# Order of the Scalar engine's work at the first head of each attention step, with tidying of wait values on the Tensor engine and of the head schedule on the Vector engine

A Trainium2 kernel in raw Bass, reviewed for correctness before it was run.

## The reference

~~~python
import numpy as np
import jax
import jax.numpy as jnp
def _softmax(x, axis=-1):
    return jax.nn.softmax(x, axis=axis)
def _gelu(x):
    return jax.nn.gelu(x, approximate=True)
def _silu(x):
    return jax.nn.silu(x)
def _sigmoid(x):
    return jax.nn.sigmoid(x)
def _layernorm(x, axis=-1, eps=1e-05):
    m = jnp.mean(x, axis=axis, keepdims=True)
    v = jnp.var(x, axis=axis, keepdims=True)
    return (x - m) / jnp.sqrt(v + eps)
def _scatter_add(tgt, idx, src, axis=0):
    return tgt.at[idx].add(src)
def _segment_sum(src, seg, n):
    return jax.ops.segment_sum(src, seg, n)
kernel_name = 'mk_decoder_postln_d1_seqx_r4_7d43ac'
def setup_inputs(seed: int=0):
    np.random.seed(seed)
    _w = jnp.asarray
    def _rec_inputs():
        import jax
        import jax.numpy as jnp
        _rk = jax.random.key(seed)
        x = -0.0002928 + 1 * jax.random.normal(jax.random.fold_in(_rk, 1), (32, 256, 256), jnp.float32)
        _lenS = 256 - jax.random.randint(jax.random.fold_in(_rk, 7), (32,), 0, max(1, 256 // 4) + 1, jnp.int32)
        _lenS2 = 256 - jax.random.randint(jax.random.fold_in(_rk, 8), (32,), 0, max(1, 256 // 4) + 1, jnp.int32)
        _ctx_1024P = jax.random.normal(jax.random.fold_in(_rk, 11), (32, 16, 256), jnp.float32)
        _ctx_1024c = jax.random.dirichlet(jax.random.fold_in(_rk, 511), 0.3 * jnp.ones((16,), jnp.float32), (32, 256))
        _ctx_1024t = jnp.einsum('bsk,bkd->bsd', _ctx_1024c, _ctx_1024P)
        _ctx_1024t = _ctx_1024t * jax.lax.rsqrt(jnp.mean(jnp.square(_ctx_1024t)) + 1e-12) * 0.953939
        ctx_1024 = -1.39393e-06 + 0.999914 * (_ctx_1024t + 0.3 * jax.random.normal(jax.random.fold_in(_rk, 611), (32, 256, 256), jnp.float32))
        _validS = jnp.arange(256)[None, :] < _lenS[:, None]
        _validS2 = jnp.arange(256)[None, :] < _lenS2[:, None]
        _causal = jnp.tril(jnp.ones((256, 256), dtype=bool))
        mask_BxSxS2_bf0 = jnp.logical_not(jnp.ones((32, 256, 256), dtype=bool))
        return (x, ctx_1024, mask_BxSxS2_bf0)
    x, ctx_1024, mask_BxSxS2_bf0 = _rec_inputs()
    def _L0_attn_setup():
        import jax, jax.numpy as jnp
        import numpy as np
        L, B, D = (1024, 4, 256)
        key = jax.random.key(seed)
        k1, k2, k3, k4 = jax.random.split(key, 4)
        return {'x': jax.random.normal(k1, (L, B, D), dtype=jnp.float32), 'lmlg': jax.random.normal(k2, (D,), dtype=jnp.float32), 'theta': jax.random.normal(k3, (D,), dtype=jnp.float32), 'last_conv_init': jax.random.normal(k4, (D,), dtype=jnp.float32)}
    _L0_attn_all = _L0_attn_setup()
    _L0_attn_in = {k: v for k, v in _L0_attn_all.items() if k in ('lmlg', 'theta', 'last_conv_init')}
    del _L0_attn_all
    def _L0_xattn_setup():
        import jax, jax.numpy as jnp
        import numpy as np
        H = 16
        C = 256
        EPS = 1e-05
        key = jax.random.key(seed)
        ks = jax.random.split(key, 10)
        B, T = (2, 512)
        s = 0.02
        return {'Q': jax.random.normal(ks[0], (B, T, C), jnp.float32), 'K': jax.random.normal(ks[1], (B, T, C), jnp.float32), 'V': jax.random.normal(ks[2], (B, T, C), jnp.float32), 'key_pad_masks': jnp.zeros((B, T, T), jnp.bool_), 'query_pad_masks': jnp.zeros((B, T, T), jnp.bool_), 'Wq': jax.random.normal(ks[3], (C, C), jnp.float32) * s, 'bq': jnp.zeros((C,), jnp.float32), 'Wk': jax.random.normal(ks[4], (C, C), jnp.float32) * s, 'bk': jnp.zeros((C,), jnp.float32), 'Wv': jax.random.normal(ks[5], (C, C), jnp.float32) * s, 'bv': jnp.zeros((C,), jnp.float32), 'ln_g': jnp.ones((C,), jnp.float32), 'ln_b': jnp.zeros((C,), jnp.float32)}
    _L0_xattn_all = _L0_xattn_setup()
    _L0_xattn_in = {k: v for k, v in _L0_xattn_all.items() if k in ('Wq', 'bq', 'Wk', 'bk', 'Wv', 'bv', 'ln_g', 'ln_b')}
    del _L0_xattn_all
    def _L0_ffn_setup():
        import jax, jax.numpy as jnp
        import numpy as np
        EPS = 1e-06
        N_EXPERTS = 8
        def _rms_norm(x, scale, eps=EPS):
            mean_sq = jnp.mean(x.astype(jnp.float32) ** 2, axis=-1, keepdims=True)
            s = scale.astype(jnp.float32) * jax.lax.rsqrt(mean_sq + eps)
            return x * s.astype(x.dtype)
        def _dist2(x, y):
            nx = jnp.sum(x ** 2, axis=-1)[..., :, None]
            ny = jnp.sum(y ** 2, axis=-1)[..., None, :]
            return nx + ny - 2.0 * (x @ y.T)
        key = jax.random.key(seed)
        ks = jax.random.split(key, 5)
        dim, hidden, E = (256, 512, N_EXPERTS)
        x = jax.random.normal(ks[0], (4, 512, dim), dtype=jnp.float32)
        scale = jnp.ones((dim,), dtype=jnp.float32)
        centroids = jax.random.normal(ks[1], (E, dim), dtype=jnp.float32)
        up_w = jax.random.normal(ks[2], (E, dim, hidden * 2), dtype=jnp.float32) * dim ** (-0.5)
        down_w = jax.random.normal(ks[3], (E, hidden, dim), dtype=jnp.float32) * hidden ** (-0.5)
        return {'x': x, 'scale': scale, 'centroids': centroids, 'up_w': up_w, 'down_w': down_w}
    _L0_ffn_all = _L0_ffn_setup()
    _L0_ffn_in = {k: v for k, v in _L0_ffn_all.items() if k in ('scale', 'centroids', 'up_w', 'down_w')}
    del _L0_ffn_all
    return {'x': x, 'ctx_1024': ctx_1024, 'mask_BxSxS2_bf0': mask_BxSxS2_bf0, 'L0_attn_lmlg': _L0_attn_in['lmlg'], 'L0_attn_theta': _L0_attn_in['theta'], 'L0_attn_last_conv_init': _L0_attn_in['last_conv_init'], 'L0_xattn_Wq': _L0_xattn_in['Wq'], 'L0_xattn_bq': _L0_xattn_in['bq'], 'L0_xattn_Wk': _L0_xattn_in['Wk'], 'L0_xattn_bk': _L0_xattn_in['bk'], 'L0_xattn_Wv': _L0_xattn_in['Wv'], 'L0_xattn_bv': _L0_xattn_in['bv'], 'L0_xattn_ln_g': _L0_xattn_in['ln_g'], 'L0_xattn_ln_b': _L0_xattn_in['ln_b'], 'L0_ffn_scale': _L0_ffn_in['scale'], 'L0_ffn_centroids': _L0_ffn_in['centroids'], 'L0_ffn_up_w': _L0_ffn_in['up_w'], 'L0_ffn_down_w': _L0_ffn_in['down_w']}
def reference(x, ctx_1024, mask_BxSxS2_bf0, L0_attn_lmlg, L0_attn_theta, L0_attn_last_conv_init, L0_xattn_Wq, L0_xattn_bq, L0_xattn_Wk, L0_xattn_bk, L0_xattn_Wv, L0_xattn_bv, L0_xattn_ln_g, L0_xattn_ln_b, L0_ffn_scale, L0_ffn_centroids, L0_ffn_up_w, L0_ffn_down_w):
    import jax
    import jax.numpy as jnp
    def _L0_attn_ref(x, lmlg, theta, last_conv_init):
        import jax, jax.numpy as jnp
        import numpy as np
        L, B, D = (1024, 4, 256)
        seq_len, batch, dim = x.shape
        gamma = jnp.exp(-jnp.exp(lmlg))
        c = gamma * jnp.exp(1j * theta)
        n = jnp.arange(seq_len)[:, None]
        filt = c[None, :] ** n
        filt_fft = jnp.fft.fft(filt, n=2 * seq_len, axis=0)
        x_fft = jnp.fft.fft(x, n=2 * seq_len, axis=0)
        conv_filter_x = jnp.fft.ifft(filt_fft[:, None, :] * x_fft, axis=0)[:seq_len]
        last_conv = jax.lax.stop_gradient(jnp.broadcast_to(last_conv_init.astype(conv_filter_x.dtype), (batch, dim)))
        conv_with_past = conv_filter_x + last_conv[None, :, :] * filt[:, None, :] * c[None, None, :]
        return conv_with_past.real * x
    def _L0_xattn_ref(Q, K, V, key_pad_masks, query_pad_masks, Wq, bq, Wk, bk, Wv, bv, ln_g, ln_b):
        import jax, jax.numpy as jnp
        import numpy as np
        H = 16
        C = 256
        EPS = 1e-05
        Qp = jax.nn.relu(Q @ Wq + bq)
        Kp = jax.nn.relu(K @ Wk + bk)
        Vp = jax.nn.relu(V @ Wv + bv)
        B, T, _ = Qp.shape
        dh = C // H
        q = Qp.reshape(B, T, H, dh)
        k = Kp.reshape(B, T, H, dh)
        v = Vp.reshape(B, T, H, dh)
        scores = jnp.einsum('bqhd,bkhd->bhqk', q, k) / dh ** 0.5
        probs = jax.nn.softmax(scores, axis=-1)
        out = jnp.einsum('bhqk,bkhd->bqhd', probs, v).reshape(B, T, C)
        out = out + Qp
        mean = jnp.mean(out, axis=-1, keepdims=True)
        var = jnp.var(out, axis=-1, keepdims=True)
        return ln_g * (out - mean) / jnp.sqrt(var + EPS) + ln_b
    def _L0_ffn_ref(x, scale, centroids, up_w, down_w):
        import jax, jax.numpy as jnp
        import numpy as np
        EPS = 1e-06
        N_EXPERTS = 8
        def _rms_norm(x, scale, eps=EPS):
            mean_sq = jnp.mean(x.astype(jnp.float32) ** 2, axis=-1, keepdims=True)
            s = scale.astype(jnp.float32) * jax.lax.rsqrt(mean_sq + eps)
            return x * s.astype(x.dtype)
        def _dist2(x, y):
            nx = jnp.sum(x ** 2, axis=-1)[..., :, None]
            ny = jnp.sum(y ** 2, axis=-1)[..., None, :]
            return nx + ny - 2.0 * (x @ y.T)
        skip = x
        xn = _rms_norm(x, scale)
        ids = jnp.argmin(_dist2(xn, centroids), axis=-1)
        out = jnp.zeros_like(x)
        for e in range(N_EXPERTS):
            h = jnp.einsum('bsd,dh->bsh', xn, up_w[e])
            a, g = jnp.split(h, 2, axis=-1)
            y = jnp.einsum('bsh,hd->bsd', a * jax.nn.silu(g), down_w[e])
            out = jnp.where((ids == e)[..., None], y, out)
        return out + skip
    x = _layernorm(x + _L0_attn_ref(x, L0_attn_lmlg, L0_attn_theta, L0_attn_last_conv_init), axis=-1)
    x = _layernorm(x + _L0_xattn_ref(x, ctx_1024, ctx_1024, mask_BxSxS2_bf0, mask_BxSxS2_bf0, L0_xattn_Wq, L0_xattn_bq, L0_xattn_Wk, L0_xattn_bk, L0_xattn_Wv, L0_xattn_bv, L0_xattn_ln_g, L0_xattn_ln_b), axis=-1)
    x = _layernorm(x + _L0_ffn_ref(x, L0_ffn_scale, L0_ffn_centroids, L0_ffn_up_w, L0_ffn_down_w), axis=-1)
    return x
_drawn_inputs = setup_inputs
def setup_inputs(seed=0):
    import zlib
    import numpy as np
    out = dict(_drawn_inputs(seed))
    spreads = {'L0_xattn_bq': (0.0, 0.1),
     'L0_xattn_bk': (0.0, 0.1),
     'L0_xattn_bv': (0.0, 0.1),
     'L0_xattn_ln_g': (1.0, 0.2),
     'L0_xattn_ln_b': (0.0, 0.1),
     'L0_ffn_scale': (1.0, 0.2)}
    factors = {}
    for name, (base, spread) in spreads.items():
        noise = np.random.default_rng([zlib.crc32(name.encode()), seed]).standard_normal(out[name].shape)
        drawn = base * np.exp(spread * noise) if base else spread * noise
        out[name] = jnp.asarray(drawn.astype(out[name].dtype))
    for name, factor in factors.items():
        out[name] = (out[name] * factor).astype(out[name].dtype)
    return out
~~~

## The kernel before

This version passed the check below.

Parts that the change does not touch are left out, as marked.

~~~python
import numpy as np
import concourse.bass as bass
from concourse import mybir
from contextlib import ExitStack
F32 = mybir.dt.float32
F32R = mybir.dt.float32r
BF16 = mybir.dt.bfloat16
U32 = mybir.dt.uint32
I32 = mybir.dt.int32
ALU = mybir.AluOpType
ACT = mybir.ActivationFunctionType
AX = mybir.AxisListType
P = 128
SEQ, TOK, C = 32, 256, 256
NCH = C // P
NTC = TOK // P
H = 16
DH = C // H
HPC = H // NCH
E, HID = 8, 512
HCH = HID // P
UPW, DNW = NCH * 2 * HID, HCH * C
LN_EPS, RMS_EPS = 1e-5, 1e-6
ROWW = C + 2
CAP = SEQ * TOK + P
PAD = E * CAP
NTILES = SEQ * TOK // P + E - 1
SETUP_DVE = 15
UP_STEPS = (-2, -1, 0, 1, 2, 3, SEQ - 1, SEQ)
UNROLL = 8
NOID = 1 << 20
STACK = 3 * DH
AUG = STACK + 2
TWO_PI_A = 6.28125
TWO_PI_B = float(np.float32(2 * np.pi - TWO_PI_A))
TWO_PI_C = float(np.float32(2 * np.pi - TWO_PI_A - TWO_PI_B))
ROUND = 1.5 * 2 ** 23
class Item:
# ... lines 39 to 45 left out
    def mod(self, m):
        return self.k % m
    def times(self, c, j=0):
        return self.i * (UNROLL * c) + (self.k * c + j) if self.runtime else self.k * c + j
    def uses(self, m):
# ... lines 51 to 53 left out
def build(nc, x, ctx_in, lmlg, theta, last_conv, Wq, bq, Wk, bk, Wv, bv, ln_g, ln_b, ffn_scale, centroids, up_w, down_w, out):
    stack = ExitStack()
    with stack:
        def sb(name, shape, dt=F32):
            return stack.enter_context(nc.sbuf_tensor(name, shape, dt))
        def bank(name, scope=stack):
            return scope.enter_context(nc.psum_tensor(name, [P, 512], F32))
        def sem(name):
            return stack.enter_context(nc.semaphore(name))
        q_dram = nc.dram_tensor("q_pieces", (2, NCH, 2, P, TOK), F32)
        k_dram = nc.dram_tensor("k_pieces", (2, NCH, 2, P, TOK), F32)
        m_dram = nc.dram_tensor("neg_max", (2, 2, 2, HPC, TOK), F32)
        buckets = nc.dram_tensor("buckets", (PAD + P, ROWW), F32)
# ... lines 67 to 77 left out
        def sb1(name, shape, dt=F32):
            return phase1.enter_context(nc.sbuf_tensor(name, shape, dt))
        with phase1:
# ... lines 81 to 105 left out
            x1 = sb1("x1", [P, 4, NTC, C])
            x1T = sb1("x1T", [P, NCH, TOK])
            ctT = sb1("ctT", [P, NCH, TOK])
            q32 = sb1("q32", [P, NCH, TOK])
# ... lines 110 to 115 left out
            VW = DH + 1
# ... lines 117 to 156 left out
            names = """angles_in params setup_pool setup_dve setup_act setup_pe pads ups ident_ok
                x_in0 x_in1 ctx_in0 ctx_in1 conv u_ok ln1 rstd1 x1_ok x1T_pe x1T_ok ctT_pe ctT_ok
                q_pe q_ok k_pe k_ok q_cut k_cut v_pe v_ok q_out0 q_out1 k_out0 k_out1 stack0 stack1 s_pe max_ok
                negT neg_hi neg_ok neg_out neg_in0 neg_in1 t_pe exp_ok pv o_ev x_pe o_ok qn_pe qn_ok oq_ok lnx rstdx
                x1b_ok y_ok ln2 rstd2 x2_ok ms_ok rms xn_ok nx_ok xnT_pe xnT_ok dist_pe pick rank_pe slot_ok
                id_ok scat0 scat1 pool_waits sp_waits dve_waits"""
# ... lines 163 to 165 left out
            def wait(eng, name, item, per=1, j=None):
                if not item.runtime and item.k >= SEQ:
                    item, j = Item(0, SEQ - 1), per
                wait_value(eng, name, item.times(per, per if j is None else j))
            def wait_value(eng, name, v):
                sm = s[name] if isinstance(name, str) else name
# ... lines 172 to 203 left out
            def _(sp):
                def load_x(item):
# ... lines 206 to 208 left out
                    wait(sp, "u_ok", item - 2)
                    sp.dma_start(xt[:, p], x_v[:, bass.ds(item.times(NTC), NTC), :]).then_inc(x_in[p], 16)
                def load_context(item):
                    if not active(item):
                        return
                    p = item.mod(2)
                    wait(sp, "ctT_pe", item - 2)
                    sp.dma_start(ct[:, p], c_v[:, bass.ds(item.times(NTC), NTC), :]).then_inc(ctx_in_s[p], 16)
                def write_neg(item, half):
                    if not active(item):
# ... lines 219 to 300 left out
            def _(pool):
# ... lines 302 to 374 left out
                def step(t):
# ... lines 376 to 381 left out
                    if active(a):
                        wait(pool, "x1_ok", a, 2)
                        wait(pool, "x1T_pe", a)
                        g.tensor_tensor(x1[:, a.mod(4)], x1[:, a.mod(4)], b_bc[:, :].unsqueeze(1).to_broadcast([P, NTC, C]),
                                        ALU.add).then_inc(s["x1b_ok"], 1)
                    cut(n, q32[:, :, :], q_hi, q_lo, "q_ok", "q_cut", q_out)
                    conv_products(t + 3, 1)
                    if not first:
                        rstd(t + 2, "ln1", 4, mv1, rs1, "rstd1")
                    conv_sum(t + 3, 0)
                    cut(n, k32[:, :, :], k_hi, k_lo, "k_ok", "k_cut", k_out)
                    conv_sum(t + 3, 1)
                    rstd(a, "lnx", 4, mvx, rsx, "rstdx")
                    if active(b):
                        p = b.mod(2)
                        wait(pool, "slot_ok", b, 7)
                        wait(pool, "id_ok", b, 2)
                        for c in range(NTC):
                            g.indirect_dma_start(out=buckets[:, :], out_offset=bass.IndirectOffsetOnAxis(ap=slot[:, p, c:c + 1], axis=0),
                                                 in_=row[:, p, c, :], in_offset=None, bounds_check=PAD - 1,
                                                 oob_is_err=False).then_inc(scat[p], 16)
                    conv_input(t + 3)
                    rstd(a, "ln2", 4, mv2, rs2, "rstd2")
                conv_products(Item(0, 0), 0)
                conv_products(Item(0, 0), 1)
                conv_sum(Item(0, 0), 0)
                conv_sum(Item(0, 0), 1)
                conv_input(Item(0, 0))
                steps(pool, step)
            @block.scalar
            def _(act):
                a_ = nc.scalar
                act.wait_ge(s["angles_in"], 2 * 16)
                a_.activation(lm_t, lm_t, ACT.Exp).then_inc(s["setup_act"], 1)
                act.wait_ge(s["setup_act"], 1)
                a_.activation(decay_re[:, :], lm_t, ACT.Exp, scale=-1.0).then_inc(s["setup_act"], 1)
                act.wait_ge(s["setup_dve"], 8)
                a_.activation(trig[:, 0], angle, ACT.Sin).then_inc(s["setup_act"], 1)
                a_.activation(trig[:, 1], angle2, ACT.Sin).then_inc(s["setup_act"], 1)
                def neg_upper(item, half, b):
                    wait(act, "negT", item, 2, half + 1)
                    wait_value(act, "neg_out", item.times(32, 16 * half))
                    a_.activation(nm_pieces[:, 0], M_ps[b][0:HPC, 0:TOK], ACT.Copy).then_inc(s["neg_hi"], 1)
                def copy_sums(item, pair):
                    wait(act, "pv", item, 4, 2 * pair + 2)
                    if pair == 0:
                        wait(act, "x_pe", item - 1, 2)
                    a_.activation(oT[:, 2 * pair:2 * pair + 2, :].rearrange("p g t -> p (g t)"), O_ps[:, :], ACT.Copy).then_inc(s["o_ev"], 1)
                def step(t):
                    prv, n, a, b = t - 1, t + 1, t - 2, t - 3
                    for h in range(H):
                        if active(prv):
                            wait(act, "t_pe", prv, H, h + 1)
                            if h % 4 == 0:
                                used = prv.times(4, h // 4 - 1) if h >= 8 else (prv - 1).times(4, h // 4 + 3)
                                wait_value(act, "pv", used)
                            a_.activation(probs[:, h % 8].rearrange("p k t -> p (k t)"), T_ps[h % 2][:, :], ACT.Exp,
                                          scale=DH ** -0.5).then_inc(s["exp_ok"], 1)
                        if h == 0:
                            if active(b):
                                wait(act, "x2_ok", b, 2)
                                wait(act, "rms", b - 1, 2, 1)
                                wait(act, "nx_ok", b - 1, 2)
                                for c in range(NTC):
                                    if c:
                                        wait(act, "ms_ok", b, 2, 1)
                                    a_.activation(junk[:, :], row[:, b.mod(2), c, 0:C], ACT.Square,
                                                  accum_out=ms[:, 0, c:c + 1]).then_inc(s["ms_ok"], 1)
                            if active(n):
                                wait(act, "x1T_pe", n)
                                wait(act, "q_pe", n - 1, 2)
                                a_.activation(x1T[:, :, :].rearrange("p o t -> p (o t)"), M_ps[0][:, :], ACT.Copy).then_inc(s["x1T_ok"], 1)
                        if h == 14 and active(n):
                            wait(act, "qn_pe", n)
                            wait(act, "oq_ok", n - 4, 2)
                            a_.activation(qn[:, n.mod(4)].rearrange("p c d -> p (c d)"), M_ps[2][:, :], ACT.Copy).then_inc(s["qn_ok"], 1)
                        if h == 15 and active(n + 1):
                            wait(act, "ctT_pe", n + 1)
                            wait(act, "v_pe", n, 2)
                            a_.activation(ctT[:, :, :].rearrange("p o t -> p (o t)"), M_ps[0][:, :], ACT.Copy).then_inc(s["ctT_ok"], 1)
                        if h == 1 and active(prv):
                            neg_upper(prv, 1, 2)
                        if h == 9 and active(t):
                            neg_upper(t, 0, 0)
                        if h == 2 and active(a):
                            copy_sums(a, 1)
                        if h == 3:
                            if active(n):
                                wait(act, "q_pe", n, 2)
                                wait(act, "qn_pe", n - 1)
                                wait_ring(act, q_out[(n - 1).mod(2)], n - 1, 2, 32)
                                for dst in (q_hi, q32):
                                    for c in range(NCH):
                                        a_.activation(dst[:, c], M_ps[0][:, c * TOK:(c + 1) * TOK], ACT.Relu,
                                                      bias=bq_sb[:, c:c + 1]).then_inc(s["q_ok"], 1)
                        if h == 7 and active(n):
                            wait(act, "k_pe", n, 2)
                            wait(act, "k_cut", n - 1)
                            wait_ring(act, k_out[(n - 1).mod(2)], n - 1, 2, 32)
                            for dst in (k_hi, k32):
                                for c in range(NCH):
                                    a_.activation(dst[:, c], M_ps[1][:, c * TOK:(c + 1) * TOK], ACT.Relu,
                                                  bias=bk_sb[:, c:c + 1]).then_inc(s["k_ok"], 1)
                        if h == 3 and active(b):
                            wait(act, "xnT_pe", b)
                            wait(act, "dist_pe", b - 1)
                            a_.activation(xnT[:, :, :].rearrange("p o t -> p (o t)"), M_ps[2][:, :], ACT.Copy).then_inc(s["xnT_ok"], 1)
                        if h == 13 and active(n):
                            wait(act, "v_pe", n, 2)
                            wait(act, "pv", n - 4, 4)
                            a_.activation(v_aug[:, n.mod(4), :, 0:H * VW].rearrange("p k (h w) -> p k h w", w=VW)[:, :, :, 0:DH],
                                          M_ps[1][:, :].rearrange("p (k h w) -> p k h w", k=NTC, w=DH), ACT.Relu).then_inc(s["v_ok"], 1)
                        if h == 4 and active(b):
                            wait(act, "xn_ok", b, 2)
                            wait(act, "pick", b - 1, 7, 2)
                            for c in range(NTC):
                                if c:
                                    wait(act, "nx_ok", b, 2, 1)
                                a_.activation(junk[:, :], xn[:, c], ACT.Square, accum_out=nx[:, c:c + 1]).then_inc(s["nx_ok"], 1)
                        if h == 11 and active(prv):
                            copy_sums(prv, 0)
                steps(act, step)
            @block.tensor
            def _(pe):
                t_ = nc.tensor
                pe.wait_ge(s["ident_ok"], 2)
                pe.wait_ge(s["params"], 12 * 16)
                pe.wait_ge(s["setup_pool"], 13)
                for c in range(NCH):
                    last = t_.transpose(M_ps[0][:, c * E:(c + 1) * E], cent[:, c * P:(c + 1) * P], ident[0:E, 0:E])
                last.then_inc(s["setup_pe"], 1)
                pe.wait_ge(s["setup_dve"], SETUP_DVE - 1)
                for c in range(NCH):
                    last = t_.matmul(M_ps[1][:, 0:E], ones_r[:, :].bitcast(F32), cent_sq[:, c, :], start=(c == 0), stop=(c == NCH - 1))
                last.then_inc(s["setup_pe"], 1)
                pe.wait_ge(s["setup_dve"], SETUP_DVE)
                def flip(dst, src):
                    for oc in range(NCH):
                        for tc in range(NTC):
                            last = t_.transpose(dst[:, oc * TOK + tc * P:oc * TOK + (tc + 1) * P], src[:, tc, oc * P:(oc + 1) * P], ident[:, :])
                    return last
                def neg_flip(item, half, b):
                    wait(pe, "max_ok", item, H, HPC * (half + 1))
                    for c in range(NTC):
                        last = t_.transpose(M_ps[b][0:HPC, c * P:(c + 1) * P], neg_max[:, item.mod(2), c, half * HPC:(half + 1) * HPC], ident[:, :])
                    last.then_inc(s["negT"], 1)
                def weighted_sum(item, grp):
                    wait(pe, "exp_ok", item, H, 4 * grp + 4)
                    if grp == 0:
                        wait(pe, "v_ok", item)
                    prev = item.times(2, grp // 2)
                    wait_value(pe, "o_ev", prev)
                    for kc in range(NTC):
                        for j in range(4):
                            h = 4 * grp + j
                            last = t_.matmul(O_ps[32 * j:32 * j + 32, (grp % 2) * TOK:(grp % 2 + 1) * TOK],
                                             v_aug[:, item.mod(4), kc, h * VW:h * VW + 32], probs[:, h % 8, kc, :],
                                             start=(kc == 0), stop=(kc == NTC - 1))
                    last.then_inc(s["pv"], 1)
                def project(dst, w, xT, oc):
                    for ic in range(NCH):
                        last = t_.matmul(dst[:, oc * TOK:(oc + 1) * TOK], w[:, ic, oc * P:(oc + 1) * P], xT[:, ic, :],
                                         start=(ic == 0), stop=(ic == NCH - 1))
                    return last
                def step(t):
                    cur, prv, n, a, b = t, t - 1, t + 1, t - 2, t - 3
                    for h in range(H):
                        if active(cur):
                            if h % HPC == 0:
                                wait(pe, stack_in[h // HPC], cur, 64)
                            prev = cur.times(H, h - 1)
                            wait_value(pe, "max_ok", prev)
                            base = 64 * cur.mod(2)
                            for c in range(NTC):
                                last = t_.matmul(S_ps[h % 2][:, c * TOK:(c + 1) * TOK], q_st[base:base + STACK, h, c * P:(c + 1) * P],
                                                 k_st[base:base + STACK, h, :], start=True, stop=True)
                            last.then_inc(s["s_pe"], 1)
                        if active(prv):
                            if h % HPC == 0:
                                wait(pe, neg_in[h // HPC], prv, 16)
                            prev = prv.times(H, h - 1)
                            wait_value(pe, "exp_ok", prev)
                            base = 64 * prv.mod(2)
                            for c in range(NTC):
                                last = t_.matmul(T_ps[h % 2][:, c * TOK:(c + 1) * TOK], k_st[base:base + AUG, h, c * P:(c + 1) * P],
                                                 q_st[base:base + AUG, h, :], start=True, stop=True)
                            last.then_inc(s["t_pe"], 1)
                        if h == 0 and active(n):
                            wait(pe, "x1_ok", n, 2)
                            wait(pe, "ctT_ok", n)
                            flip(M_ps[0], x1[:, n.mod(4)]).then_inc(s["x1T_pe"], 1)
                        if h == 1:
                            if active(prv):
                                wait(pe, "qn_ok", t)
                                neg_flip(prv, 1, 2)
                            if active(a):
                                weighted_sum(a, 3)
                        if h in (2, 3) and active(n):
                            wait(pe, "x1T_ok", n)
                            project(M_ps[0], wq_sb, x1T, h - 2).then_inc(s["q_pe"], 1)
                        if h == 3 and active(b):
                            wait(pe, "xn_ok", b, 2)
                            wait(pe, "neg_ok", prv, 2)
                            if not t.runtime:
                                wait(pe, "slot_ok", b - 1, 7)
                            flip(M_ps[2], xn).then_inc(s["xnT_pe"], 1)
                        if h in (4, 5) and active(a):
                            c = h - 4
                            wait(pe, "o_ev", a, 2)
                            if c == 0:
                                wait(pe, "v_ok", t)
                                if not t.runtime:
                                    wait(pe, "k_ok", t, 4)
                                    wait(pe, "o_ok", b, 4, 2)
                            else:
                                wait(pe, "q_ok", n, 4)
                                if not t.runtime:
                                    wait(pe, "ctT_ok", n)
                                    wait(pe, "neg_ok", prv, 2, 1)
                            for g4 in range(H // 4):
                                last = t_.transpose(M_ps[1 - c][:, g4 * P:(g4 + 1) * P], oT[:, g4, c * P:(c + 1) * P], ident[:, :])
                            last.then_inc(s["x_pe"], 1)
                        if h == 5 and active(b):
                            wait(pe, "xnT_ok", b)
                            for c in range(NTC):
                                for oc in range(NCH):
                                    last = t_.matmul(M_ps[2][:, c * E:(c + 1) * E], xnT[:, oc, c * P:(c + 1) * P], centT[:, oc, :],
                                                     start=(oc == 0), stop=(oc == NCH - 1))
                            last.then_inc(s["dist_pe"], 1)
                        if h == 8 and active(prv):
                            weighted_sum(prv, 0)
                        if h in (6, 7) and active(n):
                            wait(pe, "ctT_ok", n)
                            wait(pe, "o_ok", a, 4, 2)
                            wait(pe, "v_ok", t)
                            project(M_ps[1], wk_sb, ctT, h - 6).then_inc(s["k_pe"], 1)
                        if h == 10 and active(prv):
                            weighted_sum(prv, 1)
                        if h == 10:
                            if active(b):
# ... lines 622 to 629 left out
                        if h == 9:
                            if active(cur):
                                wait(pe, "o_ok", a, 4)
                                if not t.runtime:
                                    wait(pe, "q_ok", n, 4)
                                    wait(pe, "ctT_ok", n)
                                neg_flip(cur, 0, 0)
                        if h in (11, 12) and active(n):
                            c = h - 11
# ... lines 639 to 648 left out
                        if h == 14 and active(n):
                            wait(pe, "slot_ok", b, 7, 4)
                            wait(pe, "q_ok", n, 4)
                            if not t.runtime:
                                wait(pe, "neg_ok", prv, 2)
                                wait(pe, "qn_ok", t)
                            for c in range(NTC):
# ... lines 656 to 658 left out
                            last.then_inc(s["qn_pe"], 1)
                        if h == 13 and active(prv):
                            weighted_sum(prv, 2)
                        if h == 15 and active(n + 1):
                            nn = n + 1
                            wait_ring(pe, ctx_in_s[nn.mod(2)], nn, 2, 16)
                            wait(pe, "neg_ok", cur, 2, 1)
                            if not t.runtime:
                                wait(pe, "q_ok", n, 4)
# ... lines 668 to 671 left out
            def _(dve):
# ... lines 673 to 709 left out
                def step(t):
                    cur, prv, nn, a, b = t, t - 1, t + 2, t - 2, t - 3
                    for h in range(H):
                        if active(cur):
                            wait(dve, "s_pe", cur, H, h + 1)
                            if h == 0:
                                wait(dve, "negT", cur - 2, 2)
                            v.tensor_reduce(neg_max[:, cur.mod(2), :, h], S_ps[h % 2][:, :].rearrange("p (c t) -> p c t", c=NTC),
                                            AX.X, ALU.max, negate=True).then_inc(s["max_ok"], 1)
                        if h == 2 and active(prv):
                            neg_cut(prv, 1, 2)
                        if h == 2 and active(b):
                            wait(dve, "rms", b, 2)
                            wait(dve, "nx_ok", b - 1, 2)
                            wait(dve, "xnT_pe", b - 1)
                            for c in range(NTC):
                                v.scalar_tensor_tensor(xn[:, c], row[:, b.mod(2), c, 0:C], row[:, b.mod(2), c, C:C + 1], scale_bc[:, :],
                                                       ALU.mult, ALU.mult).then_inc(s["xn_ok"], 1)
                        if h == 3 and active(nn):
                            wait(dve, "x1_ok", nn - 1, 2)
                            wait(dve, "conv", nn, 5)
                            wait_ring(dve, x_in[nn.mod(2)], nn, 2, 16)
                            v.scalar_tensor_tensor(u[:, :, :], state[:, 0], 1.0, xt[:, nn.mod(2)], ALU.add, ALU.mult).then_inc(s["u_ok"], 1)
                        if h == 4 and active(nn):
                            wait(dve, "u_ok", nn)
                            wait(dve, "rstd1", nn - 1, 2)
                            stats(nn, u, st1, "ln1")
                        if h == 5:
                            if active(a):
                                divide(a, 0, 0)
                            if active(nn):
                                moments(nn, st1, mv1, "ln1")
                            if active(a):
                                divide(a, 0, 1)
                        if h == 6:
                            if active(b):
                                pick(b, 0)
                                pick(b, 1)
                        if h == 7:
                            if active(a):
                                divide(a, 1, 0)
                            if active(b):
                                pick(b, 2)
                            if active(a):
                                divide(a, 1, 1)
                            if active(b):
                                pick(b, 3)
                            if active(a):
                                add_queries(a, 0)
                            if active(b):
                                pick(b, 4)
                        if h == 8:
                            if active(b):
                                pick(b, 5)
                            if active(a):
                                add_queries(a, 1)
                            if active(b):
                                pick(b, 6)
                        if h == 9 and active(a):
                            wait(dve, "oq_ok", a, 2)
                            stats(a, oq, stx, "lnx")
                        if h == 10:
                            pass
                        if h == 9 and active(a):
                            moments(a, stx, mvx, "lnx")
                        if h == 10:
                            if active(cur):
                                neg_cut(cur, 0, 0)
                        if h == 11:
                            if active(b):
                                slots(b, 0)
                            if active(a):
                                gain(a, 0)
                            if active(b):
                                slots(b, 1)
                            if active(a):
                                gain(a, 1)
                            if active(b):
                                slots(b, 2)
                        if h == 12:
                            if active(b):
                                slots(b, 3)
                            if active(a):
                                wait(dve, "rstdx", a, 2)
                                wait(dve, "x1b_ok", a)
                                for c in range(NTC):
                                    wait(dve, "y_ok", a, 4, c + 1)
                                    v.scalar_tensor_tensor(y2[:, c], y1[:, c], rsx[:, 1, c:c + 1], x1[:, a.mod(4), c],
                                                           ALU.mult, ALU.add).then_inc(s["y_ok"], 1)
                        if h == 13 and active(nn):
                            wait(dve, "rstd1", nn, 2)
                            wait(dve, "y_ok", nn - 4, 4)
                            for c in range(NTC):
                                v.tensor_scalar(x1[:, nn.mod(4), c], u[:, c], mv1[:, c, 0:1], rs1[:, 1, c:c + 1],
                                                ALU.subtract, ALU.mult).then_inc(s["x1_ok"], 1)
                        if h == 13 and active(a):
                            wait(dve, "y_ok", a, 4)
                            stats(a, y2, st2, "ln2")
                        if h == 14 and active(a):
                            moments(a, st2, mv2, "ln2")
                        if h == 15 and active(a):
                            wait(dve, "rstd2", a, 2)
                            wait_ring(dve, scat[a.mod(2)], a - 2, 2, 16 * NTC)
                            for c in range(NTC):
                                v.tensor_scalar(row[:, a.mod(2), c, 0:C], y2[:, c], mv2[:, c, 0:1], rs2[:, 1, c:c + 1],
                                                ALU.subtract, ALU.mult).then_inc(s["x2_ok"], 1)
                            wait(dve, "id_ok", a - 1, 2)
                            v.tensor_copy(row[:, a.mod(2), :, C + 1].bitcast(I32), ids[:, :]).then_inc(s["id_ok"], 1)
                            v.tensor_scalar(ids[:, :], ids[:, :], float(TOK), None, ALU.add).then_inc(s["id_ok"], 1)
                def divide(a, c, stage):
                    src = M_ps[1 - c][:, :].rearrange("p (h w) -> p h w", w=32)
                    if stage == 0:
                        wait(dve, "x_pe", a, 2, c + 1)
                        v.reciprocal(rden[:, c], src[:, :, DH]).then_inc(s["o_ok"], 1)
                    else:
                        wait(dve, "o_ok", a, 4, 2 * c + 1)
                        v.tensor_tensor(o[:, c].rearrange("p (h w) -> p h w", w=DH), src[:, :, 0:DH],
                                        rden[:, c].unsqueeze(2).to_broadcast([P, H, DH]), ALU.mult).then_inc(s["o_ok"], 1)
                def add_queries(a, c):
                    if c == 0:
                        wait(dve, "qn_ok", a)
# ... lines 831 to 835 left out
                def gain(a, c):
                    wait(dve, "lnx", a, 4, 3 + c)
                    v.scalar_tensor_tensor(y1[:, c], oq[:, c], mvx[:, c, 0:1], g_bc[:, :],
                                           ALU.subtract, ALU.mult).then_inc(s["y_ok"], 1)
                def neg_cut(item, half, b):
                    wait(dve, "neg_hi", item, 2, half + 1)
                    v.tensor_tensor(nm_pieces[:, 1], M_ps[b][0:HPC, 0:TOK], nm_pieces[:, 0].bitcast(F32), ALU.subtract)\
# ... lines 843 to 890 left out
        def sb2(name, shape, dt=F32):
            return stack.enter_context(nc.sbuf_tensor(name, shape, dt))
# ... lines 893 to 903 left out
        RING = 4
# ... lines 905 to 926 left out
        POOL_CUTS = 3
# ... lines 928 to 938 left out
        def wait(eng, name, item, per=1, j=None):
            wait_value(eng, name, item.times(per, per if j is None else j))
        def wait_ring(eng, sm, item, ring, per):
            wait_value(eng, sm, item.uses(ring) * per)
# ... lines 943 to 954 left out
        with nc.Block() as block:
            @block.sync
            def _(sp):
# ... lines 958 to 966 left out
                def step(t):
                    n = t + 2
                    if active(n):
                        if n.runtime or n.k >= RING:
                            wait(sp, "token_ok", n - RING)
                        r = sp.value_load(tile_row[0:1, bass.ds(n.times(1), 1)], min_val=0, max_val=PAD)
                        sp.dma_start(xr[:, n.mod(RING), :], buckets[bass.ds(r, P), :]).then_inc(tile_in[n.mod(RING)], 16)
                steps(sp, step)
# ... lines 975 to 1001 left out
            def _(act):
                a_ = nc.scalar
                for e in range(E):
                    at = slice(e * UPW, (e + 1) * UPW)
                    a_.activation(up_hi[:, at], up_sb[:, at].bitcast(F32), ACT.Copy).then_inc(z["up_hi"], 1)
                def step(t):
                    m, n = t - 1, t + 1
                    if active(m):
                        wait(act, "gT_pe", m)
                        wait(act, "y_pe", m - 2)
                        a_.activation(gT[:, m.mod(2)], GT_ps[:, :], ACT.Copy).then_inc(z["gT_ok"], 1)
                    if active(t):
                        wait(act, "g_pe", t)
                        wait(act, "gated_ok", m)
                        a_.activation(gate[:, :], G_ps[:, :], ACT.Silu).then_inc(z["gate_ok"], 1)
                    if active(n):
                        wait(act, "xsT_pe", n)
                        wait(act, "a_pe", n - 2)
                        a_.activation(xsT[:, n.mod(2), 0], XT_ps[:, 0:NCH * P], ACT.Copy).then_inc(z["xsT_hi"], 1)
                steps(act, step)
            @block.tensor
            def _(pe):
# ... lines 1024 to 1035 left out
                def step(t):
# ... lines 1037 to 1043 left out
                    if active(t):
                        off = pe.value_load(tile_up[0:1, bass.ds(t.times(1), 1)], min_val=0, max_val=(E - 1) * UPW)
                        wait(pe, "xsT_lo", t)
                        wait(pe, "gate_ok", m)
# ... lines 1048 to 1057 left out
                    if active(m):
                        off = pe.value_load(tile_dn[0:1, bass.ds(m.times(1), 1)], min_val=0, max_val=(E - 1) * DNW)
                        wait(pe, "gT_ok", m)
                        wait(pe, "y2_ok", m - 1)
# ... lines 1062 to 1133 left out
TABLE = 23
_INS = ["x", "ctx_1024", "L0_attn_lmlg", "L0_attn_theta", "L0_attn_last_conv_init", "L0_xattn_Wq", "L0_xattn_bq",
        "L0_xattn_Wk", "L0_xattn_bk", "L0_xattn_Wv", "L0_xattn_bv", "L0_xattn_ln_g", "L0_xattn_ln_b",
        "L0_ffn_scale", "L0_ffn_centroids", "L0_ffn_up_w", "L0_ffn_down_w"]
_BY_CHANNEL = {"L0_xattn_Wq", "L0_xattn_bq", "L0_xattn_Wk", "L0_xattn_bk"}
def kernel(**inputs):
# ... lines 1140 to 1143 left out
    for name in _INS:
# ... lines 1145 to 1150 left out
        args.append(nc.dram_tensor(f"in_{name}", a.shape, mybir.dt.from_np(a.dtype), kind="ExternalInput").ap())
    args.append(nc.dram_tensor("out_0", (SEQ, TOK, C), F32, kind="ExternalOutput").ap())
# ... lines 1153 to 1156 left out
~~~

## The change

At head 0 of each step the Scalar engine now evacuates the transposed `x1` of the next sequence before it does the two sum-of-squares passes for the older sequence's RMS norm. The query projection at heads 2 and 3 needs `x1T`, so handing it over earlier should shorten the Tensor engine's wait. The remaining edits inline the temporary `prev` into the waits that used it, and join the split `h == 9` and `h == 10` branches on the Vector engine, keeping the instruction order.

~~~diff
--- before.py
+++ after.py
@@ -437,8 +437,12 @@
                                 wait_value(act, "pv", used)
                             a_.activation(probs[:, h % 8].rearrange("p k t -> p (k t)"), T_ps[h % 2][:, :], ACT.Exp,
                                           scale=DH ** -0.5).then_inc(s["exp_ok"], 1)
                         if h == 0:
+                            if active(n):
+                                wait(act, "x1T_pe", n)
+                                wait(act, "q_pe", n - 1, 2)
+                                a_.activation(x1T[:, :, :].rearrange("p o t -> p (o t)"), M_ps[0][:, :], ACT.Copy).then_inc(s["x1T_ok"], 1)
                             if active(b):
                                 wait(act, "x2_ok", b, 2)
                                 wait(act, "rms", b - 1, 2, 1)
                                 wait(act, "nx_ok", b - 1, 2)
@@ -446,12 +450,8 @@
                                     if c:
                                         wait(act, "ms_ok", b, 2, 1)
                                     a_.activation(junk[:, :], row[:, b.mod(2), c, 0:C], ACT.Square,
                                                   accum_out=ms[:, 0, c:c + 1]).then_inc(s["ms_ok"], 1)
-                            if active(n):
-                                wait(act, "x1T_pe", n)
-                                wait(act, "q_pe", n - 1, 2)
-                                a_.activation(x1T[:, :, :].rearrange("p o t -> p (o t)"), M_ps[0][:, :], ACT.Copy).then_inc(s["x1T_ok"], 1)
                         if h == 14 and active(n):
                             wait(act, "qn_pe", n)
                             wait(act, "oq_ok", n - 4, 2)
                             a_.activation(qn[:, n.mod(4)].rearrange("p c d -> p (c d)"), M_ps[2][:, :], ACT.Copy).then_inc(s["qn_ok"], 1)
@@ -528,10 +528,9 @@
                 def weighted_sum(item, grp):
                     wait(pe, "exp_ok", item, H, 4 * grp + 4)
                     if grp == 0:
                         wait(pe, "v_ok", item)
-                    prev = item.times(2, grp // 2)
-                    wait_value(pe, "o_ev", prev)
+                    wait_value(pe, "o_ev", item.times(2, grp // 2))
                     for kc in range(NTC):
                         for j in range(4):
                             h = 4 * grp + j
                             last = t_.matmul(O_ps[32 * j:32 * j + 32, (grp % 2) * TOK:(grp % 2 + 1) * TOK],
@@ -548,20 +547,18 @@
                     for h in range(H):
                         if active(cur):
                             if h % HPC == 0:
                                 wait(pe, stack_in[h // HPC], cur, 64)
-                            prev = cur.times(H, h - 1)
-                            wait_value(pe, "max_ok", prev)
+                            wait_value(pe, "max_ok", cur.times(H, h - 1))
                             base = 64 * cur.mod(2)
                             for c in range(NTC):
                                 last = t_.matmul(S_ps[h % 2][:, c * TOK:(c + 1) * TOK], q_st[base:base + STACK, h, c * P:(c + 1) * P],
                                                  k_st[base:base + STACK, h, :], start=True, stop=True)
                             last.then_inc(s["s_pe"], 1)
                         if active(prv):
                             if h % HPC == 0:
                                 wait(pe, neg_in[h // HPC], prv, 16)
-                            prev = prv.times(H, h - 1)
-                            wait_value(pe, "exp_ok", prev)
+                            wait_value(pe, "exp_ok", prv.times(H, h - 1))
                             base = 64 * prv.mod(2)
                             for c in range(NTC):
                                 last = t_.matmul(T_ps[h % 2][:, c * TOK:(c + 1) * TOK], k_st[base:base + AUG, h, c * P:(c + 1) * P],
                                                  q_st[base:base + AUG, h, :], start=True, stop=True)
@@ -767,15 +764,11 @@
                                 pick(b, 6)
                         if h == 9 and active(a):
                             wait(dve, "oq_ok", a, 2)
                             stats(a, oq, stx, "lnx")
-                        if h == 10:
-                            pass
-                        if h == 9 and active(a):
                             moments(a, stx, mvx, "lnx")
-                        if h == 10:
-                            if active(cur):
-                                neg_cut(cur, 0, 0)
+                        if h == 10 and active(cur):
+                            neg_cut(cur, 0, 0)
                         if h == 11:
                             if active(b):
                                 slots(b, 0)
                             if active(a):
~~~

## The check

The check is the build for the chip, then a run in the instruction-level simulator with its race detector on. The run must end, and the outputs must be finite and agree with the reference within bounds. The ways it can end:

A. it passes
B. a data race: two accesses to the same memory (SBUF, PSUM or DRAM) that nothing orders, a PSUM bank conflict among them
C. a semaphore race: a wait that different increments can meet, or an increment or clear that is not ordered with a wait and can change what the wait sees
D. deadlock or hang: instructions wait on each other for ever, whether the build finds the cycle, the simulator stops, or the run times out
E. NaN or inf turns up in an output or on the way
F. wrong values: finite, but they differ from the reference by more than the check allows
G. a read of memory that was never written or still holds another tile's data, or an access out of bounds
H. the build refuses the kernel: no space, an operand or instruction that the hardware rules do not allow, or a check of the builder such as low-precision accumulation
I. the chip stops the program with an error

## The review, before the run

**What really changes.** On the Tensor engine, `prev` was assigned and used on the next line, so inlining `cur.times(H, h - 1)`, `prv.times(H, h - 1)` and `item.times(2, grp // 2)` gives the same wait values. A use of `prev` in an omitted line would break the build, but every visible use is replaced.

On the Vector engine, `stats(a, oq, stx, "lnx")` and `moments(a, stx, mvx, "lnx")` were already issued back to back at `h == 9`, and `neg_cut(cur, 0, 0)` stays at `h == 10`. Only the swap on the Scalar engine alters a stream.

**Deadlock, the first suspicion.** The squares of `b = t-3` now sit behind `wait(act, "x1T_pe", n)` with `n = t+1`.
- The flip is at PE step t, head 0, and needs `x1_ok` n and `ctT_ok` n.
- `x1_ok` n is made by the Vector engine in step t-1 at `h == 13`, since `nn = (t-1)+2`. The squares already waited for `x2_ok` b, made in that same step at `h == 15`, which is later.
- `ctT_ok` n comes from the Scalar engine itself at step t-1, `h == 15`.
- `wait(act, "q_pe", n - 1, 2)` is PE step t-1, heads 2 and 3.
- The preceding PE work of head 0 was already required by the Exp, through `t_pe` of prv.

None of these needs `ms_ok` of b. `rstd1` for n comes from the Pool's step t-1, which asks for squares one sequence older. The downstream chain `ms_ok`, `rms`, `xn_ok` is consumed by the Vector engine at head 2 and by PE at head 3. PE emits the x1T flip at head 0, before either. No cycle forms.

**Ends of the loop.** At t = -1, n = 0 is active and b is not. The first step with both is t = 3. From t = SEQ-1 on, n is inactive and only the squares remain. Each step still adds one to `x1T_ok` and two to `ms_ok`, so all cumulative counts match.

**M_ps[0].** The x1T copy reads it after `x1T_pe`. Before that flip, PE waited for `ctT_ok` n, and the context flip itself waited for `neg_ok` of its cur, so the Vector engine's `neg_cut` read is finished. The flip's wait on `x1_ok` n also places it after the Vector engine's `divide` of step t-1. The copy therefore did not lean on the `x2_ok` wait that used to precede it. The next writer, `project(M_ps[0], wq_sb, x1T, h - 2)`, waits for `x1T_ok`. No bank conflict appears.

**x1T.** Its former readers are closed by `q_pe` n-1, count 2.

**What x1T_ok no longer implies.** It used to follow the squares in the Scalar queue; now it precedes them. The squares touch `row`, `junk` and `ms`.
- `row[b.mod(2)]` is rewritten at step t+1, `h == 15`, after `scat` of b. That scatter waits for all seven `slot_ok`, which follow from the RMS chain and hence from `ms_ok`.
- `junk` is next written at `h == 4` after `xn_ok` b, which depends on `rms` and both `ms_ok`. The earlier writer is closed by `nx_ok` b-1, and the two squares are separated by `wait(act, "ms_ok", b, 2, 1)`.
- `ms` is guarded by `rms` b-1, stage 1.

None uses `x1T_ok`. Exp at head 1 still follows both blocks, so orderings drawn from later `exp_ok` counts are unchanged. At PE head 2, where the count covers only the head-0 Exp, the work is S, T and the query projection, none touching the squares' data.

**Semaphores.** `x1T_ok` and `ms_ok` remain separate and incremented by the Scalar engine alone, so no wait gains a second way to be met.

**Layout, initialisation and numerics.** Operands, dtypes, shapes and functions are the same. The copy and squares share no data.

**Least trusted place.** The new `x1T_pe` wait ahead of the squares is the only added cross-engine edge, and the omitted Pool and SP code bears on it. The visible producer order closes it.

A 95%, B 1.5%, C 0.5%, D 2%, E 0.2%, F 0.3%, G 0.2%, H 0.2%, I 0.1%
Forecast: A

## The result

The version passed the check.

## Which parts matter

Each of these was run through the same check:

- the change without its part at lines 441 to 441 (from `if active(b):`) of the kernel before: deadlocked ("DeadlockException: Deadlock detected! / simulate(): machine quiescent with 59 timeline(s) still parked — deadlock: /   core 0 I-1151: parked on SemWait { wait: SyncWait { sync_type: semaphore, id: 123, ant_name: Some("q_ok"), wait_mode: sem_ge_imm, wait_value: Some(4), wait_reg: None }, receive_overhead_ns: 35 }")
- the change without its part at lines 450 to 453 (from `if active(n):`) of the kernel before: failed with a data race ("RaceCondition: Single-core race (core 0) / WRITE(x1T) without proper synchronization with prior op WRITE(x1T) which is Activation instruction #6, but this WRITE is only synchronized with Activation instructions through #5. / Prior Instruction I-2191 : ACT Activation wait:S[x1T_pe]>=1 out=[dt.float32@x1T_set:[[512, 128], [1, 512]]] in=[dt.float32@M0_set:[[512, 128], [1, 512]], 0, 1, 0] func=ActivationFunctionType.Copy  update:S[x1T_ok]++1")
- the change without its part at lines 532 to 533 (from `prev = item.times(2, grp // 2)`) of the kernel before: passed the check

## Why

Only one stream changes its order. On the Scalar engine at head 0, the `x1T` copy of `n = t + 1` now precedes the two squares of `b = t - 3`. The version passed, so neither the new wait position nor the lost ordering mattered to the check.

**No cycle.** The copy starts after `wait(act, "x1T_pe", n)`.
- Its holder is the Tensor engine's `flip(M_ps[0], x1[:, n.mod(4)])` at head 0 of the same step. In code order that comes after the head-0 S and T matmuls and before everything at head 1.
- The flip waits for `x1_ok` of n, which the Vector engine makes at `h == 13` of step t-1.
- It also waits for `ctT_ok` of n, made by the Scalar engine at `h == 15` of step t-1.
- The squares already waited for `x2_ok` of b, made at `h == 15` of that same Vector step.
- Nothing visible on this path needs `ms_ok` of b, so the squares can stand behind the copy. The lines that increment `rms` are left out.

**M_ps[0] and x1T.** The earlier uses of the bank are closed before the flip.
- The context copy is closed by `ctT_ok`.
- The context flip at `h == 15` itself waited for `wait(pe, "neg_ok", cur, 2, 1)`, which covers the `neg_cut` read.
- The `divide` reads stand before `x1_ok` in the Vector stream.
- `wait(act, "q_pe", n - 1, 2)` closes the readers of the old `x1T`.

The squares touch `row`, `junk` and `ms`, none of which the copy uses.

**The move has two halves, and runs show that both are needed.**

Without the inserted block there is no copy at all, because the other half still deletes the old one. At t = -1, n is 0. The Tensor engine's `wait(pe, "x1T_ok", n)` at heads 2 and 3 then has no increment to meet. The Scalar engine stands later in its own stream, at the head-3 `wait(act, "q_pe", n, 2)`, and never makes `q_ok`. The tool reports a deadlock with a waiter for `q_ok` at 4, which is n = 0's count of two destinations times two chunks. The Tensor engine is already stopped at head 2, so that waiter belongs to another engine; the message does not say which.

Without the deletion there are two copies per step. The race message names a WRITE of `x1T` after Activation instruction #6, synchronised only through #5. The visible code gives those numbers: four setup activations, then the context copy of item 0 at t = -2 as #5, then the first `x1T` copy at t = -1 as #6. At n = 0 the second copy's `q_pe` count is zero, which leaves its wait for `x1T_pe`, whose flip waited for `ctT_ok`, so it knows of #5 but not of #6. The Scalar engine's own queue order did not count as synchronisation. `x1T_ok` would also rise twice per step, but the race came first.

**The neutral parts.** The run that kept the old `prev` lines in `weighted_sum` passed. The two other inlined waits use the same expressions. The joined `h == 9` and `h == 10` branches issue the same calls in the same order. Neither was run apart.

**Not settled.** No time is shown, so whether the earlier copy helps is not known. A copy placed after the head-3 `q_pe` wait should deadlock by the same reasoning; that was not run.

## On a chip

No chip run is shown. The PSUM page of the Trainium skill says that two engines on one bank and quadrant at once raise a hardware error and can return wrong data; the semaphore orders read above should rule that out for `M_ps[0]`, but this rests on the code alone.

## The review in hindsight

The forecast was right. The deciding step was the comparison of producers: `x1_ok` of n is made at `h == 13` of Vector step t-1, while the squares had always waited for `x2_ok` of b from `h == 15` of that same step. Since `ctT_ok` of n is made earlier in the Scalar engine's own stream, and the head-0 matmuls before the flip were already required by the Exp, it follows that the copy's wait adds no visible dependence on `ms_ok` of b. The check of `M_ps[0]` without help from the old `x2_ok` wait was the other necessary piece.

The statement that the Pool "asks for squares one sequence older" goes beyond the printed code: it concerns `rms`, whose producer is in lines left out. "The visible producer order closes it" does not need that statement, because `x1_ok` of n stands before `x2_ok` of b in the Vector stream. The review named the omitted Pool code under "Least trusted place".

The review also treated the move as a single swap. It did not say that the insertion and the deletion depend on each other, which the runs show: either one alone fails, once by deadlock and once by a race.

## What to carry to other kernels

When a block is moved within one engine's stream, take every wait that now stands earlier and trace its producer back to see whether it needs the work that was pushed behind it. Check that the move is complete: here a lost copy ended in a deadlock and a doubled copy in a write-after-write race. Do not count on the Scalar engine's queue order to separate two writes of one buffer, because the race detector asked for a wait or an explicit drain that covers the first write.
